# A change to a kernel

A Trainium2 kernel in raw Bass. Each change is traced through the code before it is run; then its result is given, and at the end why.

## The inputs

The reference program's inputs, by name, type and shape:

~~~text
L0_attn_query: float32 [32, 256, 128]
L0_attn_W_qkv: float32 [384, 128]
L0_attn_b_qkv: float32 [384]
L0_attn_W_out: float32 [128, 128]
L0_attn_b_out: float32 [128]
L0_attn_quantum_weights: float32 [4, 8, 8]
L0_attn_photonic_phases: float32 [16, 128]
L0_attn_entanglement_gates: float32 [3, 8, 4]
L0_attn_superposition_logits: float32 [4]
L0_ffn_w_gate: int32 [384, 128]
L0_ffn_w_up: int32 [384, 128]
L0_ffn_w_down: int32 [128, 384]
L1_attn_Wq: float32 [128, 128]
L1_attn_Wk: float32 [128, 128]
L1_attn_Wv: float32 [128, 128]
L1_attn_Wo: float32 [128, 128]
L1_ffn_Wg: float32 [8, 128]
L1_ffn_W1: float32 [8, 128, 512]
L1_ffn_b1: float32 [8, 512]
L1_ffn_W2: float32 [8, 512, 128]
L1_ffn_b2: float32 [8, 128]
~~~

## The kernel

This version passes the check below. Parts that the changes do not touch are left out, as marked.

~~~python
from contextlib import ExitStack
import concourse.bass as bass
from concourse import mybir
F32 = mybir.dt.float32
BF16 = mybir.dt.bfloat16
U32 = mybir.dt.uint32
I32 = mybir.dt.int32
ALU = mybir.AluOpType
ACT = mybir.ActivationFunctionType
AX = mybir.AxisListType.X
P = 128
T = 2
E = 128
NH, HD = 8, 16
NC = 4
DEPTH = 3
GW = (NH - 1) * HD
HID = 384
NCH = HID // P
H1N, DK = 16, 8
NPAIR = H1N // 2
NX, CAP, FF = 8, 64, 512
NF = FF // P
GRP = 8
EPS = 1e-5
SIGN = 0x80000000
MASKED = -1e30
TWO_PI = 6.283185307179586
PI_HALF = TWO_PI / 4
TURN_HI = 6.28125
TURN_LO = TWO_PI - TURN_HI
ROUND = 12582912.0
ARENA = 28768
DVE_A_STEPS = 35
DVE_B_STEPS = 34
POOL_ORDER = "A1B1A2B1A4B3A10B1"
ACT_ORDER = "A1B1A1B3A2B3A1B9A1B2A1B1A1B3A1B2A1B2"
PE_ORDER = "A1B1A1B35A3B1A1B1A1B1A1B2A3B2A1"
DVE_ORDER = "A3B3A1B1A3B9A1B1A4B1A4B1A8B14A25B2A1B5A2B5A1"
def build(nc, A, out):
    x_in = A["L0_attn_query"]
    B = x_in.shape[0]
    ROWS = min(P, B * NX)
    HALVES = B * NX // ROWS
    NG = B // GRP
    assert B % GRP == 0 and ROWS * HALVES == B * NX
    ctx = ExitStack()
    with ctx:
        def sb(name, shape, dt=F32):
            return ctx.enter_context(nc.sbuf_tensor(name, shape, dt))
        def psum(name, shape, dt=F32):
            return ctx.enter_context(nc.psum_tensor(name, shape, dt))
        sems = {}
        def S(name):
            if name not in sems:
                sems[name] = ctx.enter_context(nc.semaphore(name))
            return sems[name]
        arena = sb("arena", [P, ARENA])
        def carver():
            at = [0]
            def carve(name, shape, dt=F32):
                n = 1
                for s in shape[1:]:
                    n *= s
                words = n if dt != BF16 else n // 2
                a = arena[0:shape[0], at[0]:at[0] + words]
                at[0] += words
                assert at[0] <= ARENA, (name, at[0])
                if dt != F32:
                    a = a.bitcast(dt)
                names = "abcde"[:len(shape) - 1]
                return a if len(shape) == 2 else a.rearrange(
                    f"p ({' '.join(names)}) -> p {' '.join(names)}", **dict(zip(names, shape[1:])))
            return carve
        first, third = carver(), carver()
        x3_d = nc.dram_tensor("x3_scratch", (B, T * P, E), F32, kind="Internal").ap()
        xn4_d = nc.dram_tensor("xn4_scratch", (B, T * P, E), F32, kind="Internal").ap()
# ... lines 78 to 85 left out
        w1 = sb("w1", [P, NX, FF])
        w2 = sb("w2", [P, NX, NF, E])
        b1 = sb("b1", [P, NX, NF])
        b2_row = sb("b2_row", [1, NX, E])
        row = sb("row", [1, 632])
        rows = sb("rows", [P, 632])
        ones_row = sb("ones_row", [1, P])
        ident = sb("ident", [P, P])
        ident_b = sb("ident_b", [P, P], BF16)
        mask_qk = sb("mask_qk", [P, 2, P], BF16)
        mask_kq = sb("mask_kq", [P, 2, P], BF16)
        pick_head = sb("pick_head", [P, H1N, P], BF16)
        slot_ids = sb("slot_ids", [P, CAP])
        neg_half = sb("neg_half", [P, 48])
        spare = sb("spare", [P, 4])
        tiny = sb("tiny", [P, 1])
# ... lines 102 to 164 left out
        HG, VW = H1N // 2, 8 * DK + 8
# ... lines 166 to 180 left out
        gate_p_all = sb("gate_p_all", [P, T, B * NX])
        prod = first("prod", [P, T, 3, 1024])
        NWP = 3
        wprod = first("wprod", [P, NWP, 1024])
        p_exp = first("p_exp", [P, 2, 2, 384])
        slots = sb("slots", [P, T, B * NX])
        xn_pair = [third(f"xn_pair_{i}", [P, 2, T, E]) for i in range(2)]
        x3_pair = [third(f"x3_pair_{i}", [P, 2, T, E]) for i in range(2)]
        y_out = [third(f"y_out_{i}", [P, 2, T, E]) for i in range(2)]
        onehot_0 = third("onehot", [P, 2 * T * NX * CAP])
        weighted_0 = third("weighted", [P, T * NX * 2 * CAP])
        x_sel = third("x_sel", [P, NX, GRP, CAP])
        h_flat = third("h_act", [P, 2 * NF * GRP * CAP])
        h_act = h_flat.rearrange("p (a f n) -> p a f n", a=2, f=NF)
        HALF = 2 * T * NX * CAP
        onehot = [a.rearrange("p (b t n) -> p b t n", b=2, t=T) for a in (onehot_0, h_flat[:, 0:HALF])]
        weighted = [a.rearrange("p (t e n) -> p t e n", t=T, e=NX) for a in (weighted_0, h_flat[:, HALF:2 * HALF])]
        y_exp = third("y_exp", [P, NX, GRP // 2, E])
        spread_flat = third("spread", [P, GRP // 2 * T * NX * P])
        spread = spread_flat.rearrange("p (m t e n) -> p m t e n", m=GRP // 2, t=T, e=NX)
        start = carver()
        raw = start("raw", [P, 384])
        raw_out = start("raw_out", [P, 128])
# ... lines 204 to 215 left out
        choice = carver()
        g_rows = choice("g_rows", [P, HALVES, 256])
        g_left = choice("g_left", [P, HALVES, 256])
        g_mask = choice("g_mask", [P, HALVES, 256])
        g_rank = choice("g_rank", [P, HALVES, 256])
        g_one = choice("g_one", [P, 256])
        g_top = choice("g_top", [P, HALVES, 8])
        pa = psum("pa", [P, T, 512])
        pb = psum("pb", [P, 512])
        pc = psum("pc", [P, 512])
        pd = psum("pd", [P, 4, 512])
        pd_b = pd[:, :, :].bitcast(BF16)
        pc_b = pc[:, :].bitcast(BF16)
        def chain(sem, steps):
            n = [0]
            def link(eng, b, ins):
                n[0] += 1
                k = n[0]
                ins.then_inc(S(sem), 1)
                yield
                eng.wait_ge(S(sem), b * steps + k)
            return link, n
        def setup_sync(sp):
            def load(dst, src, name="w_in"):
                sp.dma_start(dst, src, allow_slow_non_contiguous=True).then_inc(S(name), 16)
            flat = lambda a, n: A[n].rearrange(a)
            load(row[:, 0:16], flat("a b -> (a b)", "L0_attn_photonic_phases")[0:15 * 129 + 1:129].rearrange("(o n) -> o n", o=1), "row_in")
# ... lines 243 to 257 left out
        W_IN = 10 * 16
        def setup_scalar_dma(act):
            act.dma_start(w1[:, :, :], A["L1_ffn_W1"].rearrange("e h f -> h e f")).then_inc(S("experts_in"), 16)
            act.dma_start(w2[:, :, :, :], A["L1_ffn_W2"].rearrange("e (c p) h -> p e c h", p=P)).then_inc(S("experts_in"), 16)
            with nc.allow_non_contiguous_dma("4096 single words, once"):
                act.dma_start(b1[:, :, :], A["L1_ffn_b1"].rearrange("e (c p) -> p e c", p=P)).then_inc(S("experts_in"), 16)
            act.dma_start(b2_row[:, :, :], A["L1_ffn_b2"].rearrange("(o e) h -> o e h", o=1)).then_inc(S("experts_in"), 16)
        EXPERTS_IN = 4 * 16
        def setup_gpsimd(g):
            def step(ins):
                ins.then_inc(S("pool_setup"), 1)
            step(g.memset(ident[:, :], 0.0))
            step(g.memset(ident_b[:, :], 0.0))
            step(g.memset(mask_qk[:, :, :], 0.0))
            step(g.memset(mask_kq[:, :, :], 0.0))
            step(g.memset(pick_head[:, :, :], 1.0))
            step(g.memset(neg_half[:, :], -0.5))
            step(g.memset(stack[:, :, :, :, :], 0.0))
            step(g.iota(slot_ids[:, :], [[1, CAP]], base=0, channel_multiplier=0, allow_small_or_imprecise_dtypes=True))
            g.wait_ge(S("pool_setup"), 8)
            for m in (ident, ident_b):
                step(g.affine_select(out=m[:, :], in_=m[:, :], compare_op=ALU.not_equal, fill=1.0, base=0,
                                     pattern=[[-1, P]], channel_multiplier=1))
            step(g.affine_select(out=mask_qk[:, :, :], in_=mask_qk[:, :, :], compare_op=ALU.is_ge, fill=MASKED, base=0,
                                 pattern=[[0, 2], [-1, P]], channel_multiplier=1))
            step(g.affine_select(out=mask_kq[:, :, :], in_=mask_kq[:, :, :], compare_op=ALU.is_ge, fill=MASKED, base=0,
                                 pattern=[[0, 2], [1, P]], channel_multiplier=-1))
            step(g.affine_select(out=pick_head[:, :, :], in_=pick_head[:, :, :], compare_op=ALU.is_ge, fill=0.0, base=0,
                                 pattern=[[-3, H1N], [0, P]], channel_multiplier=1))
            g.wait_ge(S("pool_setup"), 13)
            step(g.affine_select(out=pick_head[:, :, :], in_=pick_head[:, :, :], compare_op=ALU.is_ge, fill=0.0, base=2,
                                 pattern=[[3, H1N], [0, P]], channel_multiplier=-1))
            g.wait_ge(S("pool_setup"), 14)
        POOL_SETUP = 14
        def setup_vector(v):
            n = [0]
            def link(ins):
                n[0] += 1
                ins.then_inc(S("dve_setup"), 1)
                v.wait_ge(S("dve_setup"), n[0])
            link(v.memset(ones_row[:, :], 1.0))
# ... lines 299 to 341 left out
            link(v.tensor_reduce(tmp[:, 40:41], sl_v, AX, ALU.max))
            v.tensor_scalar(tmp[:, 44:48], sl_v, tmp[:, 40:41], None, ALU.subtract).then_inc(S("sup_off"), 1)
            v.wait_ge(S("sup_exp"), 1)
            link(v.tensor_reduce(tmp[:, 52:53], tmp[:, 48:52], AX, ALU.add))
# ... lines 346 to 351 left out
            link(v.tensor_scalar(scaled_up, raw_up.bitcast(I32), 1.0 / 127.0, None, ALU.mult))
            v.tensor_scalar(scaled_down, raw_down.bitcast(I32), 0.5 / 127.0, None, ALU.mult).then_inc(S("w_scaled"), 1)
            v.wait_ge(S("w_turned"), 1)
            link(v.tensor_copy(w_qkv_t[:, :], pd[:, 0, 0:384]))
# ... lines 356 to 362 left out
        def setup_scalar(act):
            act.wait_ge(S("angles"), 1)
            act.activation(sines, ang, ACT.Sin).then_inc(S("sines"), 1)
            act.wait_ge(S("sup_off"), 1)
            act.activation(tmp[:, 48:52], tmp[:, 44:48], ACT.Exp).then_inc(S("sup_exp"), 1)
            act.wait_ge(S("setup_done"), 1)
        def setup_tensor(pe):
            pe.wait_ge(S("row_in"), 6 * 16)
            pe.wait_ge(S("dve_setup"), 1)
            pe.matmul(pa[:, 0, 0:504], ones_row[:, :], row[:, 0:504], start=True, stop=True)
            pe.matmul(pa[:, 1, 0:128], ones_row[:, :], row[:, 504:632], start=True, stop=True).then_inc(S("rows_ps"), 1)
            pe.wait_ge(S("pool_setup"), POOL_SETUP)
            pe.wait_ge(S("w_scaled"), 1)
            for c in range(3):
                cs = slice(c * 128, c * 128 + 128)
                pe.transpose(pd[:, 0, cs], raw[:, cs], ident[:, :])
                pe.transpose(pd[:, 1, cs], scaled[:, cs], ident[:, :])
                pe.transpose(pd[:, 2, cs], scaled_up[:, cs], ident[:, :])
                pe.transpose(pd[:, 3, cs], scaled_down[:, cs], ident[:, :])
            pe.transpose(pb[:, 0:128], wout_s, ident[:, :])
            pe.transpose(pc[:, 0:NX], raw_route, ident[0:NX, 0:NX]).then_inc(S("w_turned"), 1)
            pe.wait_ge(S("setup_done"), 1)
        heads = lambda a, n=NH: a.rearrange("p (i d) -> p i d", d=HD)
        def norm_apply(v, src, mv, rstd, dst, done):
            for t in range(T):
                v.tensor_scalar(dst[:, t, :], src[:, t, :], mv[:, t, 0:1], rstd[:, t:t + 1],
                                ALU.subtract, ALU.mult).then_inc(S(done), 1)
        link_a, count_a = chain("dve_a", DVE_A_STEPS)
        link_b, count_b = chain("dve_b", DVE_B_STEPS)
        def vector_a(v, b):
            count_a[0] = 0
            L = lambda ins: link_a(v, b, ins)
# ... lines 395 to 406 left out
            v.wait_ge(S("dve_a"), b * DVE_A_STEPS + 4)
            v.tensor_scalar(var_a[:, :], mv_a[:, :, 1], EPS, None, ALU.add).then_inc(S("a_var"), 1)
            yield
            v.wait_ge(S("a_rstd"), b + 1)
# ... lines 411 to 417 left out
            yield from L(v.tensor_reduce(ssq[:, :], qkv_sq[:, :].rearrange("p (g d) -> p g d", d=HD), AX, ALU.add))
            v.tensor_scalar(ssq[:, :], ssq[:, :], 1e-24, None, ALU.max).then_inc(S("a_ssq"), 1)
            yield
            v.wait_ge(S("a_rnorm"), 2 * b + 1)
            rn = rnorm[:, :].rearrange("p (t g) -> p t g", t=T)
            q4 = qkv[:, :, :].rearrange("p t (g d) -> p t g d", d=HD)
            v.tensor_tensor(state[:, 0, :, :, :].rearrange("p t k (i d) -> p t (k i) d", d=HD), q4[:, :, 0:16, :],
                            rn[:, :, 0:16].unsqueeze(3).broadcast_to([P, T, 16, HD]), ALU.mult).then_inc(S("a_state"), 1)
            st = state[:, :, :, :, :].rearrange("p c t k n -> p c (t k) n")
            st8 = state[:, :, :, :, :].rearrange("p c t k n -> p (c t k) n")
# ... lines 428 to 512 left out
        def prod4(t, k):
            return prod[:, t, k, :].rearrange("p (i j d) -> p i j d", i=NH, d=HD)
        def over_j(a):
            return heads(a).unsqueeze(2).broadcast_to([P, NH, NH, HD])
        def over_i(a):
            return heads(a).unsqueeze(1).broadcast_to([P, NH, NH, HD])
        def vector_clip(v, b, t):
            v.wait_ge(S("a_mag"), 2 * b + t + 1)
            yield from link_a(v, b, v.tensor_scalar(mag[:, t, :], mag[:, t, :], 1e-6, 1.0, ALU.max, ALU.min))
            v.scalar_tensor_tensor(clipped[:, t, :].bitcast(U32), pa[:, t, :].bitcast(U32), SIGN,
                                   mag[:, t, :].bitcast(U32), ALU.bitwise_and, ALU.bitwise_or).then_inc(S("a_clip"), 1)
# ... lines 524 to 635 left out
        def vector_b(v, b):
            count_b[0] = 0
            L = lambda ins: link_b(v, b, ins)
# ... lines 639 to 707 left out
        def part(p, k):
            return p[:, k, :, :].rearrange("p t (h d) -> p (t h) d", d=DK)
        def put(k, first, n, step, p):
            return (stack[:, k, :, first:first + (n - 1) * step + 1:step, :],
                    part(p, k).unsqueeze(2).broadcast_to([P, T * H1N, n, DK]))
        def gpsimd_norm(g, b, n):
            g.wait_ge(S("b_var"), 3 * b + n + 1)
            g.tensor_tensor(rstd_b[:, :], var_b[:, :], neg_half[:, 0:2], ALU.pow).then_inc(S("b_rstd"), 1)
# ... lines 716 to 731 left out
        def scalar_xnt(act, b, n):
            act.wait_ge(S("b_xnt"), 3 * b + n + 1)
            act.activation(xnt_b[:, :], pc[:, 0:256], ACT.Copy).then_inc(S("b_xnts"), 1)
        def scalar_b(act, b):
# ... lines 736 to 771 left out
            act.activation(max_t[:, 0:256], pc_b[:, 768:1024], ACT.Copy)
            act.activation(max_t[:, 256:384], pc_b[:, 896:1024], ACT.Copy).then_inc(S("b_mts"), 1)
            for h in range(NPAIR):
                s = h % 2
# ... lines 776 to 781 left out
            act.wait_ge(S("b_pv"), 8 * b + 8)
            act.activation(o_raw[0:VW, :], pc[0:VW, :], ACT.Copy).then_inc(S("b_oraw"), 1)
            yield
            act.wait_ge(S("b_ot"), b + 1)
            act.activation(o_t[:, :], pd[:, 0, 0:256], ACT.Copy).then_inc(S("b_ots"), 1)
            yield
            scalar_xnt(act, b, 2)
# ... lines 789 to 792 left out
        def tensor_xnt(pe, b, n):
            pe.wait_ge(S("b_xn"), 6 * b + 2 * n + 2)
            pe.transpose(pc[:, 0:128], xn_b[:, 0, :], ident[:, :])
            pe.transpose(pc[:, 128:256], xn_b[:, 1, :], ident[:, :]).then_inc(S("b_xnt"), 1)
            yield
            pe.wait_ge(S("b_xnts"), 3 * b + n + 1)
        def tensor_b(pe, b):
# ... lines 800 to 831 left out
            def qk(k, h, t0, n=1):
                lo = 64 * (h % 2)
                return stack_t[lo:lo + 48, k, h // 2, t0 * P:(t0 + n) * P]
# ... lines 835 to 837 left out
            def on_diagonal(o):
                return o.rearrange("p (a n) -> p a n", n=P)[:, 0:3:2, :]
# ... lines 840 to 854 left out
            def scores(h2):
                if h2 >= 2:
                    pe.wait_ge(S("b_e"), 8 * b + h2 - 1)
                for h in (2 * h2, 2 * h2 + 1):
                    o = pd[:, 2 * (h2 % 2) + h % 2, :]
                    pe.matmul(on_diagonal(o), ident_b[:, :], mask_kq[:, :, :], start=True, stop=False, skip_group_check=True)
                    pe.matmul(o[:, 0:384], pick_head[:, h, :], max_t[:, :], start=False, stop=False, skip_group_check=True)
                    pe.matmul(o[:, 0:256], qk(1, h, 0), qk(0, h, 0, 2), start=False, stop=True, skip_group_check=True)
                    mm = pe.matmul(o[:, 256:384], qk(1, h, 1), qk(0, h, 1), start=False, stop=True, skip_group_check=True)
                mm.then_inc(S("b_s2"), 1)
            def values(h2):
                pe.wait_ge(S("b_e"), 8 * b + h2 + 1)
                for h in (2 * h2, 2 * h2 + 1):
                    p = p_exp[:, h2 % 2, h % 2, :]
                    g, j = divmod(h, HG)
                    v_of = lambda t: v_pad[:, 2 * t + g, j * VW:j * VW + VW]
                    o = pc[0:VW, g * 256:g * 256 + 256]
                    pe.matmul(o, v_of(0), p[:, 0:256], start=(j == 0), stop=False, skip_group_check=True)
                    mm = pe.matmul(o[:, 128:256], v_of(1), p[:, 256:384], start=False, stop=(j == HG - 1), skip_group_check=True)
                mm.then_inc(S("b_pv"), 1)
# ... lines 875 to 892 left out
            pe.transpose(pd[:, 0, 0:128], o_n[:, 0, :], ident[:, :])
            pe.transpose(pd[:, 0, 128:256], o_n[:, 1, :], ident[:, :]).then_inc(S("b_ot"), 1)
            yield
            pe.wait_ge(S("b_ots"), b + 1)
# ... lines 897 to 907 left out
        def sync_a(sp, b):
            sp.wait_ge(S("x_taken"), b)
            sp.dma_start(x_land[:, :, :], tiles(x_in[b])).then_inc(S("x_in"), 16)
        def sync_b(sp, b):
            sp.wait_ge(S("x3_ready"), b + 1)
            sp.dma_start(tiles(x3_d[b]), x3[:, :, :]).then_inc(S("x3_gone"), 16)
            sp.wait_ge(S("b_xn"), 6 * b + 6)
            sp.dma_start(tiles(xn4_d[b]), xn_b[:, :, :]).then_inc(S("xn4_gone"), 16)
        def vector_choose(v):
            n = [0]
            def link(ins):
                n[0] += 1
                ins.then_inc(S("dve_choose"), 1)
                v.wait_ge(S("dve_choose"), n[0])
            v.wait_ge(S("rows_turned"), 1)
            R = ROWS
            for h in range(HALVES):
                link(v.tensor_copy(g_rows[0:R, h, :], pd[0:R, h, 0:256]))
            link(v.memset(g_one, 1.0))
            src = g_rows
            for k in range(CAP // 8):
                for h in range(HALVES):
                    v.max(g_top[0:R, h, :], src[0:R, h, :]).then_inc(S("dve_choose"), 1)
                    n[0] += 1
                v.wait_ge(S("dve_choose"), n[0])
                for h in range(HALVES):
                    v.match_replace(g_left[0:R, h, :], g_top[0:R, h, :], src[0:R, h, :], -1.0).then_inc(S("dve_choose"), 1)
                    n[0] += 1
                v.wait_ge(S("dve_choose"), n[0])
                src = g_left
            for h in range(HALVES):
                link(v.tensor_scalar(g_mask[0:R, h, :], g_left[0:R, h, :], 0.0, None, ALU.is_lt))
                link(v.tensor_tensor_scan(g_rank[0:R, h, :], g_one[0:R, :], g_mask[0:R, h, :], 0.0, ALU.mult, ALU.add))
                link(v.tensor_tensor(g_rank[0:R, h, :], g_rank[0:R, h, :], g_mask[0:R, h, :], ALU.mult))
                link(v.tensor_scalar(g_rank[0:R, h, :], g_rank[0:R, h, :], -1.0, None, ALU.add))
            v.tensor_copy(g_top[0:R, 0, 0:1], g_one[0:R, 0:1]).then_inc(S("ranks"), 1)
            v.wait_ge(S("slots_turned"), 1)
            for t in range(T):
                for h in range(HALVES):
                    link(v.tensor_copy(slots[:, t, h * R:h * R + R], pd[:, 2 + t, h * 128:h * 128 + R]))
            v.tensor_copy(spare[:, 3:4], g_one[:, 0:1]).then_inc(S("chosen"), 1)
            v.wait_ge(S("chosen"), 1)
        def tensor_choose(pe):
            pe.wait_ge(S("b_gate"), B)
            R = ROWS
            for h in range(HALVES):
                for t in range(T):
                    mm = pe.transpose(pd[0:R, h, t * P:t * P + P], gate_p_all[:, t, h * R:h * R + R], ident[:, :])
            mm.then_inc(S("rows_turned"), 1)
            pe.wait_ge(S("ranks"), 1)
            for t in range(T):
                for h in range(HALVES):
                    mm = pe.transpose(pd[:, 2 + t, h * 128:h * 128 + R], g_rank[0:R, h, t * P:t * P + P], ident[0:R, 0:R])
            mm.then_inc(S("slots_turned"), 1)
        NM = GRP // 2
        PAIRS_FREE = {"c_sel": 3, "c_turned": 5, "c_added": 2, "out_gone_0": 1, "out_gone_1": 1}
        def load_xn(sp, g, m):
            sp.wait_ge(S("c_sel"), 2 * (g * NM + m) + 1)
            sp.dma_start(xn_pair[m % 2].rearrange("p b t e -> p (b t) e"), pairs(xn4_d, g, m)).then_inc(S(f"c_xn_in_{m % 2}"), 16)
        def load_x3(sp, g, m):
            sp.wait_ge(S("c_added"), g * NM + m + 1)
            sp.dma_start(x3_pair[m % 2].rearrange("p b t e -> p (b t) e"), pairs(x3_d, g, m)).then_inc(S(f"c_x3_in_{m % 2}"), 16)
        def store_out(sp, g, m):
            sp.wait_ge(S("c_added"), g * NM + m + 3)
            sp.dma_start(pairs(out, g, m), y_out[m % 2].rearrange("p b t e -> p (b t) e")).then_inc(S(f"out_gone_{m % 2}"), 16)
        def sync_experts(sp, g, last):
            for m in range(2, NM):
                load_xn(sp, g, m)
            load_x3(sp, g, 0)
            load_x3(sp, g, 1)
            if not last:
                load_xn(sp, g + 1, 0)
                load_xn(sp, g + 1, 1)
            for m in range(NM):
                store_out(sp, g, m)
                if m + 2 < NM:
                    load_x3(sp, g, m + 2)
        def pairs(d, g, m):
            flat = d.rearrange("b (t p) e -> p (b t) e", p=P)
            return flat[:, bass.ds(g * (GRP * T) + m * 2 * T, 2 * T), :]
        def oh(a, b):
            return a[:, b, :, :].rearrange("p t (e s) -> p t e s", s=CAP)
        def gate_columns(g, m, b):
            return bass.ds(g * (GRP * NX) + (2 * m + b) * NX, NX)
        def vector_experts(v, g):
            def make_onehot(m):
                v.wait_ge(S("c_sel"), 2 * NM * g + 2 * m + 1)
                for b in range(2):
                    where = slots[:, :, gate_columns(g, m, b)].unsqueeze(3).broadcast_to([P, T, NX, CAP])
                    v.tensor_tensor(oh(onehot[m % 2], b), slot_ids[:, :].unsqueeze(1).unsqueeze(1).broadcast_to([P, T, NX, CAP]),
                                    where, ALU.is_equal).then_inc(S("c_onehot"), 1)
            def keep_spread(m):
                for k in range(4):
                    v.wait_ge(S("c_turned"), 4 * NM * g + 4 * m + k + 6)
                    v.tensor_copy(spread_flat[:, m * 2048 + k * 512:m * 2048 + k * 512 + 512], pd[:, k, :]).then_inc(S("c_spread"), 1)
            make_onehot(0)
            for m in range(NM):
                if m + 1 < NM:
                    make_onehot(m + 1)
                keep_spread(m)
            for e in range(NX):
                v.wait_ge(S("c_y"), NX * g + e + 1)
                v.tensor_copy(y_exp[:, e, :, :].rearrange("p m n -> p (m n)"), pa[:, e % 2, :]).then_inc(S("c_yexp"), 1)
            for m in range(NM):
                v.wait_ge(S(f"c_x3_in_{m % 2}"), 16 * (NM // 2 * g + m // 2) + 16)
                v.wait_ge(S("c_scattered"), NM * g + m + 1)
                v.wait_ge(S(f"out_gone_{m % 2}"), 16 * (NM // 2 * g + m // 2) + 1)
                for b, bank in enumerate(banks(m)):
                    y = v.tensor_tensor(y_out[m % 2][:, b, :, :].rearrange("p t e -> p (t e)"),
                                        x3_pair[m % 2][:, b, :, :].rearrange("p t e -> p (t e)"), bank[:, 0:256], ALU.add)
                y.then_inc(S("c_added"), 1)
        def banks(m):
            return (pc, pb) if m % 2 == 0 else (pd[:, 0, :], pd[:, 1, :])
        def gpsimd_experts(gp, g):
            for m in range(NM):
                gp.wait_ge(S("c_turned"), 4 * NM * g + 4 * m + 1)
                for b in range(2):
                    weight = gate_p_all[:, :, gate_columns(g, m, b)].unsqueeze(3).broadcast_to([P, T, NX, CAP])
                    gp.wait_ge(S("c_onehot"), 2 * NM * g + 2 * m + b + 1)
                    gp.tensor_tensor(weighted[m % 2][:, :, :, b * CAP:b * CAP + CAP], oh(onehot[m % 2], b), weight,
                                     ALU.mult).then_inc(S("c_weighted"), 1)
        def scalar_experts(act, g):
            for m in range(NM):
                for b in range(2):
                    act.wait_ge(S("c_sel"), GRP * g + 2 * m + b + 4)
                    act.activation(x_sel[:, :, 2 * m + b, :], pa[:, b, :].rearrange("p (e s) -> p e s", s=CAP),
                                   ACT.Copy).then_inc(S("c_xsel"), 1)
            for e in range(NX):
                for f in range(NF):
                    act.wait_ge(S("c_h"), NX * NF * g + NF * e + f + 1)
                    if f == 0 and e >= 2:
                        act.wait_ge(S("c_y"), NX * g + e - 1)
                    act.activation(h_act[:, e % 2, f, :], pd[:, f, :], ACT.Gelu_apprx_tanh, bias=b1[:, e, f:f + 1])\
                        .then_inc(S("c_gelu"), 1)
        def tensor_experts(pe, g):
            for m in range(NM):
                pe.wait_ge(S(f"c_xn_in_{m % 2}"), 16 * (NM // 2 * g + m // 2) + 16)
                pe.wait_ge(S("c_onehot"), 2 * NM * g + 2 * m + 2)
                for b in range(2):
                    if m:
                        pe.wait_ge(S("c_xsel"), GRP * g + 2 * m + b - 1)
                    for t in range(T):
                        mm = pe.matmul(pa[:, b, :], xn_pair[m % 2][:, b, t, :], onehot[m % 2][:, b, t, :],
                                       start=(t == 0), stop=(t == T - 1))
                    mm.then_inc(S("c_sel"), 1)
                pe.wait_ge(S("c_weighted"), 2 * NM * g + 2 * m + 2)
                if m:
                    pe.wait_ge(S("c_spread"), 4 * NM * g + 4 * m)
                else:
                    pe.wait_ge(S("c_added"), NM * g + 2)
                for k in range(4):
                    for j in range(4):
                        t, e = divmod(4 * k + j, NX)
                        mm = pe.transpose(pd[:, k, j * P:j * P + P], weighted[m % 2][:, t, e, :], ident[:, :])
                    mm.then_inc(S("c_turned"), 1)
            pe.wait_ge(S("c_xsel"), GRP * g + GRP)
            pe.wait_ge(S("c_spread"), 4 * NM * g + 4 * NM)
            def up(e):
                for f in range(NF):
                    if e:
                        pe.wait_ge(S("c_gelu"), NX * NF * g + NF * (e - 1) + f + 1)
                    pe.matmul(pd[:, f, :], w1[:, e, f * P:f * P + P], x_sel[:, e, :, :].rearrange("p b s -> p (b s)"),
                              start=True, stop=True).then_inc(S("c_h"), 1)
            def down(e):
                pe.wait_ge(S("c_gelu"), NX * NF * g + NF * e + NF)
                if e >= 2:
                    pe.wait_ge(S("c_yexp"), NX * g + e - 1)
                for m in range(NM):
                    o = pa[:, e % 2, m * E:m * E + E]
                    pe.matmul(o, ones_row[:, :], b2_row[:, e, :], start=True, stop=False)
                    for f in range(NF):
                        mm = pe.matmul(o, h_act[:, e % 2, f, m * P:m * P + P], w2[:, e, f, :], start=False, stop=(f == NF - 1))
                mm.then_inc(S("c_y"), 1)
            for e in range(NX + 1):
                if e < NX:
                    up(e)
                if e:
                    down(e - 1)
            pe.wait_ge(S("c_yexp"), NX * g + NX)
            for m in range(NM):
                pe.wait_ge(S("c_added"), NM * g + m + 1)
                for t in range(T):
                    for e in range(NX):
                        for b, bank in enumerate(banks(m)):
                            lo = b * CAP
                            mm = pe.matmul(bank[:, t * E:t * E + E], spread[lo:lo + CAP, m, t, e, :],
                                           y_exp[lo:lo + CAP, e, m, :], start=(e == 0), stop=(e == NX - 1))
                mm.then_inc(S("c_scattered"), 1)
        def pieces_of(order):
            runs = order.replace("A", " A").replace("B", " B").split()
            return "".join(r[0] * int(r[1:]) for r in runs)
        def both(stage_a, stage_b, eng, b, order):
            run = {"A": stage_a(eng, b), "B": stage_b(eng, b - 1)}
            for s in pieces_of(order):
                next(run[s])
            assert all(next(r, None) is None for r in run.values())
        def alone(stage, eng, b):
            for _ in stage(eng, b):
                pass
        def sequences(stage_a, stage_b, eng, order):
            alone(stage_a, eng, 0)
            with eng.Fori(1, B) as b:
                both(stage_a, stage_b, eng, b, order)
            alone(stage_b, eng, B - 1)
        block = ctx.enter_context(nc.Block())
        @block.sync
        def _(sp):
            setup_sync(sp)
            sp.dma_start(x_land[:, :, :], tiles(x_in[0])).then_inc(S("x_in"), 16)
            with sp.Fori(1, B) as b:
                sync_a(sp, b)
                sync_b(sp, b - 1)
            sync_b(sp, B - 1)
            sp.wait_ge(S("x3_gone"), 16 * B + 1)
            sp.wait_ge(S("xn4_gone"), 16 * B + 1)
            sp.wait_ge(S("chosen"), 1)
            load_xn(sp, 0, 0)
            load_xn(sp, 0, 1)
            if NG > 1:
                with sp.Fori(0, NG - 1) as g:
                    sync_experts(sp, g, False)
            sync_experts(sp, NG - 1, True)
            for i in range(2):
                sp.wait_ge(S(f"out_gone_{i}"), 16 * (NM // 2) * NG + 1)
        @block.gpsimd
        def _(g):
            setup_gpsimd(g)
            sequences(gpsimd_a, gpsimd_b, g, POOL_ORDER)
            g.wait_ge(S("chosen"), 1)
            with g.Fori(0, NG) as group:
                gpsimd_experts(g, group)
        @block.scalar
        def _(act):
            setup_scalar_dma(act)
            setup_scalar(act)
            act.wait_ge(S("pool_setup"), POOL_SETUP)
            sequences(scalar_a, scalar_b, act, ACT_ORDER)
            act.wait_ge(S("experts_in"), EXPERTS_IN)
            with act.Fori(0, NG) as g:
                scalar_experts(act, g)
        @block.tensor
        def _(pe):
            setup_tensor(pe)
            sequences(tensor_a, tensor_b, pe, PE_ORDER)
            tensor_choose(pe)
            pe.wait_ge(S("experts_in"), EXPERTS_IN)
            with pe.Fori(0, NG) as g:
                tensor_experts(pe, g)
        @block.vector
        def _(v):
            setup_vector(v)
            for name in ("x3_gone", "xn4_gone"):
                v.sem_inc(S(name), 1)
            for name, count in PAIRS_FREE.items():
                v.sem_inc(S(name), count)
            v.wait_ge(S("pool_setup"), POOL_SETUP)
            sequences(vector_a, vector_b, v, DVE_ORDER)
            vector_choose(v)
            with v.Fori(0, NG) as g:
                vector_experts(v, g)
_INS = ["L0_attn_query", "L0_attn_W_qkv", "L0_attn_b_qkv", "L0_attn_W_out", "L0_attn_b_out",
# ... lines 1169 to 1172 left out
def kernel(**inputs):
# ... lines 1174 to 1179 left out
    for name in _INS:
        a = _np.ascontiguousarray(inputs[name])
        arrays[f"in_{name}"] = a
        args[name] = nc.dram_tensor(f"in_{name}", a.shape, _mybir.dt.from_np(a.dtype), kind="ExternalInput").ap()
    shape = inputs["L0_attn_query"].shape
    out = nc.dram_tensor("out_x", shape, _mybir.dt.float32, kind="ExternalOutput").ap()
# ... lines 1186 to 1189 left out
~~~

## The check

Each version is built for the chip and then run in the instruction-level simulator with its race detector on. The run must end, and the outputs must be finite and agree with the reference within bounds. A version can fail by a data race, a semaphore race, a deadlock, NaN or inf, wrong values, a read of memory that it has not written, or a refusal by the build. The simulator fills memory that was never written with NaN and refuses most reads of bytes that still belong to an earlier tile. The race detector takes semaphore waits and drains, with what follows from them, as order. Queue order serves between TensorE's matmuls and transposes, except in the row-tile case below; on another engine it does not order a compute instruction's write after an earlier compute instruction's read, whatever the distance. It also counts as data races, when nothing orders them, two engines on one PSUM bank and 32-partition quadrant, reads included; two matmuls from different row tiles of one tiling mode into one bank and quadrant; and two Pool instructions in which different Q7 cores both read or both write the same 16 partitions, the cores being counted from each operand's start partition. A wait on an engine's compute instruction covers its earlier compute instructions. Most reads of SBUF or PSUM bytes last written under another tensor's name are refused, padding included.

## Change 1, to the kernel above

~~~diff
--- before.py
+++ after.py
@@ -86,7 +86,7 @@
         w1 = sb("w1", [P, NX, FF])
         w2 = sb("w2", [P, NX, NF, E])
         b1 = sb("b1", [P, NX, NF])
-        b2_row = sb("b2_row", [1, NX, E])
+        b2_row = sb("b2_row", [1, NX * E])
         row = sb("row", [1, 632])
         rows = sb("rows", [P, 632])
         ones_row = sb("ones_row", [1, P])
@@ -95,7 +95,6 @@
         mask_qk = sb("mask_qk", [P, 2, P], BF16)
         mask_kq = sb("mask_kq", [P, 2, P], BF16)
         pick_head = sb("pick_head", [P, H1N, P], BF16)
-        slot_ids = sb("slot_ids", [P, CAP])
         neg_half = sb("neg_half", [P, 48])
         spare = sb("spare", [P, 4])
         tiny = sb("tiny", [P, 1])
@@ -183,21 +182,19 @@
         NWP = 3
         wprod = first("wprod", [P, NWP, 1024])
         p_exp = first("p_exp", [P, 2, 2, 384])
-        slots = sb("slots", [P, T, B * NX])
-        xn_pair = [third(f"xn_pair_{i}", [P, 2, T, E]) for i in range(2)]
+        x_rows = [third(f"x_rows_{i}", [P, NX, E]) for i in range(2)]
         x3_pair = [third(f"x3_pair_{i}", [P, 2, T, E]) for i in range(2)]
         y_out = [third(f"y_out_{i}", [P, 2, T, E]) for i in range(2)]
-        onehot_0 = third("onehot", [P, 2 * T * NX * CAP])
-        weighted_0 = third("weighted", [P, T * NX * 2 * CAP])
         x_sel = third("x_sel", [P, NX, GRP, CAP])
-        h_flat = third("h_act", [P, 2 * NF * GRP * CAP])
-        h_act = h_flat.rearrange("p (a f n) -> p a f n", a=2, f=NF)
-        HALF = 2 * T * NX * CAP
-        onehot = [a.rearrange("p (b t n) -> p b t n", b=2, t=T) for a in (onehot_0, h_flat[:, 0:HALF])]
-        weighted = [a.rearrange("p (t e n) -> p t e n", t=T, e=NX) for a in (weighted_0, h_flat[:, HALF:2 * HALF])]
+        h_act = third("h_act", [P, 2, NF, GRP * CAP])
         y_exp = third("y_exp", [P, NX, GRP // 2, E])
-        spread_flat = third("spread", [P, GRP // 2 * T * NX * P])
-        spread = spread_flat.rearrange("p (m t e n) -> p m t e n", m=GRP // 2, t=T, e=NX)
+        spread = third("spread", [P, GRP // 2, NX, T * P])
+        b2_all = third("b2_all", [P, NX, E])
+        token_ids = third("token_ids", [P, T * P])
+        row_of_batch = third("row_of_batch", [P, B // 2, NX])
+        chosen_at = third("chosen_at", [P, B // 2 * NX])
+        chosen_row = third("chosen_row", [P, B // 2 * NX], U32)
+        chosen_gate = third("chosen_gate", [P, B // 2 * NX])
         start = carver()
         raw = start("raw", [P, 384])
         raw_out = start("raw_out", [P, 128])
@@ -216,10 +213,9 @@
         choice = carver()
         g_rows = choice("g_rows", [P, HALVES, 256])
         g_left = choice("g_left", [P, HALVES, 256])
-        g_mask = choice("g_mask", [P, HALVES, 256])
-        g_rank = choice("g_rank", [P, HALVES, 256])
-        g_one = choice("g_one", [P, 256])
-        g_top = choice("g_top", [P, HALVES, 8])
+        g_val = choice("g_val", [P, HALVES, CAP])
+        g_at = choice("g_at", [P, HALVES, CAP], U32)
+        g_twice = choice("g_twice", [P, HALVES, 2, 2 * CAP])
         pa = psum("pa", [P, T, 512])
         pb = psum("pb", [P, 512])
         pc = psum("pc", [P, 512])
@@ -261,7 +257,7 @@
             act.dma_start(w2[:, :, :, :], A["L1_ffn_W2"].rearrange("e (c p) h -> p e c h", p=P)).then_inc(S("experts_in"), 16)
             with nc.allow_non_contiguous_dma("4096 single words, once"):
                 act.dma_start(b1[:, :, :], A["L1_ffn_b1"].rearrange("e (c p) -> p e c", p=P)).then_inc(S("experts_in"), 16)
-            act.dma_start(b2_row[:, :, :], A["L1_ffn_b2"].rearrange("(o e) h -> o e h", o=1)).then_inc(S("experts_in"), 16)
+            act.dma_start(b2_row[:, :], A["L1_ffn_b2"].rearrange("(o e) h -> o (e h)", o=1)).then_inc(S("experts_in"), 16)
         EXPERTS_IN = 4 * 16
         def setup_gpsimd(g):
             def step(ins):
@@ -273,8 +269,7 @@
             step(g.memset(pick_head[:, :, :], 1.0))
             step(g.memset(neg_half[:, :], -0.5))
             step(g.memset(stack[:, :, :, :, :], 0.0))
-            step(g.iota(slot_ids[:, :], [[1, CAP]], base=0, channel_multiplier=0, allow_small_or_imprecise_dtypes=True))
-            g.wait_ge(S("pool_setup"), 8)
+            g.wait_ge(S("pool_setup"), 7)
             for m in (ident, ident_b):
                 step(g.affine_select(out=m[:, :], in_=m[:, :], compare_op=ALU.not_equal, fill=1.0, base=0,
                                      pattern=[[-1, P]], channel_multiplier=1))
@@ -284,11 +279,11 @@
                                  pattern=[[0, 2], [1, P]], channel_multiplier=-1))
             step(g.affine_select(out=pick_head[:, :, :], in_=pick_head[:, :, :], compare_op=ALU.is_ge, fill=0.0, base=0,
                                  pattern=[[-3, H1N], [0, P]], channel_multiplier=1))
-            g.wait_ge(S("pool_setup"), 13)
+            g.wait_ge(S("pool_setup"), 12)
             step(g.affine_select(out=pick_head[:, :, :], in_=pick_head[:, :, :], compare_op=ALU.is_ge, fill=0.0, base=2,
                                  pattern=[[3, H1N], [0, P]], channel_multiplier=-1))
-            g.wait_ge(S("pool_setup"), 14)
-        POOL_SETUP = 14
+            g.wait_ge(S("pool_setup"), 13)
+        POOL_SETUP = 13
         def setup_vector(v):
             n = [0]
             def link(ins):
@@ -923,30 +918,39 @@
             R = ROWS
             for h in range(HALVES):
                 link(v.tensor_copy(g_rows[0:R, h, :], pd[0:R, h, 0:256]))
-            link(v.memset(g_one, 1.0))
             src = g_rows
             for k in range(CAP // 8):
+                top = slice(8 * k, 8 * k + 8)
                 for h in range(HALVES):
-                    v.max(g_top[0:R, h, :], src[0:R, h, :]).then_inc(S("dve_choose"), 1)
+                    v.max(g_val[0:R, h, top], src[0:R, h, :]).then_inc(S("dve_choose"), 1)
                     n[0] += 1
                 v.wait_ge(S("dve_choose"), n[0])
                 for h in range(HALVES):
-                    v.match_replace(g_left[0:R, h, :], g_top[0:R, h, :], src[0:R, h, :], -1.0).then_inc(S("dve_choose"), 1)
+                    v.max_index(g_at[0:R, h, top], g_val[0:R, h, top], src[0:R, h, :]).then_inc(S("dve_choose"), 1)
+                    n[0] += 1
+                v.wait_ge(S("dve_choose"), n[0])
+                for h in range(HALVES):
+                    v.match_replace(g_left[0:R, h, :], g_val[0:R, h, top], src[0:R, h, :], -1.0).then_inc(S("dve_choose"), 1)
                     n[0] += 1
                 v.wait_ge(S("dve_choose"), n[0])
                 src = g_left
             for h in range(HALVES):
-                link(v.tensor_scalar(g_mask[0:R, h, :], g_left[0:R, h, :], 0.0, None, ALU.is_lt))
-                link(v.tensor_tensor_scan(g_rank[0:R, h, :], g_one[0:R, :], g_mask[0:R, h, :], 0.0, ALU.mult, ALU.add))
-                link(v.tensor_tensor(g_rank[0:R, h, :], g_rank[0:R, h, :], g_mask[0:R, h, :], ALU.mult))
-                link(v.tensor_scalar(g_rank[0:R, h, :], g_rank[0:R, h, :], -1.0, None, ALU.add))
-            v.tensor_copy(g_top[0:R, 0, 0:1], g_one[0:R, 0:1]).then_inc(S("ranks"), 1)
-            v.wait_ge(S("slots_turned"), 1)
-            for t in range(T):
-                for h in range(HALVES):
-                    link(v.tensor_copy(slots[:, t, h * R:h * R + R], pd[:, 2 + t, h * 128:h * 128 + R]))
-            v.tensor_copy(spare[:, 3:4], g_one[:, 0:1]).then_inc(S("chosen"), 1)
-            v.wait_ge(S("chosen"), 1)
+                for kind, got in enumerate((g_at, g_val)):
+                    v.tensor_copy(g_twice[0:R, h, kind, :].rearrange("p (b s) -> p b s", b=2),
+                                  got[0:R, h, :].unsqueeze(1).broadcast_to([R, 2, CAP])).then_inc(S("listed"), 1)
+            v.wait_ge(S("lists_turned"), 1)
+            for kind, dst in enumerate((chosen_at, chosen_gate)):
+                for odd in range(2):
+                    half = slice(odd * CAP, odd * CAP + CAP)
+                    link(v.tensor_copy(dst[half, :].rearrange("p (m e) -> p m e", e=NX),
+                                       pd[half, 2 + kind, 0:B * NX].rearrange("p (m b e) -> p m b e", b=2, e=NX)[:, :, odd, :]))
+            v.wait_ge(S("numbers"), 3)
+            v.tensor_tensor(chosen_row[:, :], chosen_at[:, :], row_of_batch[:, :, :].rearrange("p m e -> p (m e)"),
+                            ALU.add).then_inc(S("chosen"), 1)
+            v.wait_ge(S("b2_turned"), 1)
+            for i in range(2):
+                v.tensor_copy(b2_all[:, i * 4:i * 4 + 4, :].rearrange("p e h -> p (e h)"), pa[:, i, :]).then_inc(S("b2_spread"), 1)
+            v.wait_ge(S("b2_spread"), 2)
         def tensor_choose(pe):
             pe.wait_ge(S("b_gate"), B)
             R = ROWS
@@ -954,30 +958,27 @@
                 for t in range(T):
                     mm = pe.transpose(pd[0:R, h, t * P:t * P + P], gate_p_all[:, t, h * R:h * R + R], ident[:, :])
             mm.then_inc(S("rows_turned"), 1)
-            pe.wait_ge(S("ranks"), 1)
-            for t in range(T):
+            pe.wait_ge(S("x1_ready"), B)
+            pe.wait_ge(S("experts_in"), EXPERTS_IN)
+            for i in range(2):
+                mm = pe.matmul(pa[:, i, :], ones_row[:, :], b2_row[:, i * 512:i * 512 + 512], start=True, stop=True)
+            mm.then_inc(S("b2_turned"), 1)
+            pe.wait_ge(S("listed"), 2 * HALVES)
+            for kind in range(2):
                 for h in range(HALVES):
-                    mm = pe.transpose(pd[:, 2 + t, h * 128:h * 128 + R], g_rank[0:R, h, t * P:t * P + P], ident[0:R, 0:R])
-            mm.then_inc(S("slots_turned"), 1)
+                    mm = pe.transpose(pd[:, 2 + kind, h * 128:h * 128 + R], g_twice[0:R, h, kind, :], ident[0:R, 0:R])
+            mm.then_inc(S("lists_turned"), 1)
         NM = GRP // 2
-        PAIRS_FREE = {"c_sel": 3, "c_turned": 5, "c_added": 2, "out_gone_0": 1, "out_gone_1": 1}
-        def load_xn(sp, g, m):
-            sp.wait_ge(S("c_sel"), 2 * (g * NM + m) + 1)
-            sp.dma_start(xn_pair[m % 2].rearrange("p b t e -> p (b t) e"), pairs(xn4_d, g, m)).then_inc(S(f"c_xn_in_{m % 2}"), 16)
+        PAIRS_FREE = {"c_added": 2, "out_gone_0": 1, "out_gone_1": 1}
         def load_x3(sp, g, m):
             sp.wait_ge(S("c_added"), g * NM + m + 1)
             sp.dma_start(x3_pair[m % 2].rearrange("p b t e -> p (b t) e"), pairs(x3_d, g, m)).then_inc(S(f"c_x3_in_{m % 2}"), 16)
         def store_out(sp, g, m):
             sp.wait_ge(S("c_added"), g * NM + m + 3)
             sp.dma_start(pairs(out, g, m), y_out[m % 2].rearrange("p b t e -> p (b t) e")).then_inc(S(f"out_gone_{m % 2}"), 16)
-        def sync_experts(sp, g, last):
-            for m in range(2, NM):
-                load_xn(sp, g, m)
+        def sync_experts(sp, g):
             load_x3(sp, g, 0)
             load_x3(sp, g, 1)
-            if not last:
-                load_xn(sp, g + 1, 0)
-                load_xn(sp, g + 1, 1)
             for m in range(NM):
                 store_out(sp, g, m)
                 if m + 2 < NM:
@@ -985,29 +986,34 @@
         def pairs(d, g, m):
             flat = d.rearrange("b (t p) e -> p (b t) e", p=P)
             return flat[:, bass.ds(g * (GRP * T) + m * 2 * T, 2 * T), :]
-        def oh(a, b):
-            return a[:, b, :, :].rearrange("p t (e s) -> p t e s", s=CAP)
-        def gate_columns(g, m, b):
-            return bass.ds(g * (GRP * NX) + (2 * m + b) * NX, NX)
+        def gpsimd_numbers(gp):
+            gp.wait_ge(S("b_gate"), B)
+            gp.iota(token_ids[:, :], [[1, T * P]], base=0, channel_multiplier=0, allow_small_or_imprecise_dtypes=True)\
+                .then_inc(S("numbers"), 1)
+            for odd in range(2):
+                half = slice(odd * CAP, odd * CAP + CAP)
+                gp.wait_ge(S("numbers"), odd + 1)
+                gp.iota(row_of_batch[half, :, :], [[2 * T * P, B // 2], [0, NX]], base=odd * T * P, channel_multiplier=0,
+                        allow_small_or_imprecise_dtypes=True).then_inc(S("numbers"), 1)
+        def gpsimd_gather(gp, k):
+            m = k % NM
+            if k >= 2:
+                gp.wait_ge(S("c_turned"), 2 * (k - 2) + 2)
+            for e in range(NX):
+                c = k * NX + e
+                gp.indirect_dma_start(x_rows[m % 2][:, e, :], None, xn4_d.rearrange("b n e -> (b n) e"),
+                                      bass.IndirectOffsetOnAxis(ap=chosen_row[:, c:c + 1], axis=0)).then_inc(S(f"c_rows_in_{m % 2}"), 16)
         def vector_experts(v, g):
-            def make_onehot(m):
-                v.wait_ge(S("c_sel"), 2 * NM * g + 2 * m + 1)
-                for b in range(2):
-                    where = slots[:, :, gate_columns(g, m, b)].unsqueeze(3).broadcast_to([P, T, NX, CAP])
-                    v.tensor_tensor(oh(onehot[m % 2], b), slot_ids[:, :].unsqueeze(1).unsqueeze(1).broadcast_to([P, T, NX, CAP]),
-                                    where, ALU.is_equal).then_inc(S("c_onehot"), 1)
-            def keep_spread(m):
-                for k in range(4):
-                    v.wait_ge(S("c_turned"), 4 * NM * g + 4 * m + k + 6)
-                    v.tensor_copy(spread_flat[:, m * 2048 + k * 512:m * 2048 + k * 512 + 512], pd[:, k, :]).then_inc(S("c_spread"), 1)
-            make_onehot(0)
             for m in range(NM):
-                if m + 1 < NM:
-                    make_onehot(m + 1)
-                keep_spread(m)
+                for e in range(NX):
+                    c = bass.ds(g * (NM * NX) + m * NX + e, 1)
+                    ins = v.tensor_scalar(spread[:, m, e, :], token_ids[:, :], chosen_at[:, c], chosen_gate[:, c],
+                                          ALU.is_equal, ALU.mult)
+                ins.then_inc(S("c_spread"), 1)
             for e in range(NX):
                 v.wait_ge(S("c_y"), NX * g + e + 1)
-                v.tensor_copy(y_exp[:, e, :, :].rearrange("p m n -> p (m n)"), pa[:, e % 2, :]).then_inc(S("c_yexp"), 1)
+                v.tensor_tensor(y_exp[:, e, :, :], pa[:, e % 2, :].rearrange("p (m n) -> p m n", m=NM),
+                                b2_all[:, e, :].unsqueeze(1).broadcast_to([P, NM, E]), ALU.add).then_inc(S("c_yexp"), 1)
             for m in range(NM):
                 v.wait_ge(S(f"c_x3_in_{m % 2}"), 16 * (NM // 2 * g + m // 2) + 16)
                 v.wait_ge(S("c_scattered"), NM * g + m + 1)
@@ -1018,20 +1024,14 @@
                 y.then_inc(S("c_added"), 1)
         def banks(m):
             return (pc, pb) if m % 2 == 0 else (pd[:, 0, :], pd[:, 1, :])
-        def gpsimd_experts(gp, g):
-            for m in range(NM):
-                gp.wait_ge(S("c_turned"), 4 * NM * g + 4 * m + 1)
-                for b in range(2):
-                    weight = gate_p_all[:, :, gate_columns(g, m, b)].unsqueeze(3).broadcast_to([P, T, NX, CAP])
-                    gp.wait_ge(S("c_onehot"), 2 * NM * g + 2 * m + b + 1)
-                    gp.tensor_tensor(weighted[m % 2][:, :, :, b * CAP:b * CAP + CAP], oh(onehot[m % 2], b), weight,
-                                     ALU.mult).then_inc(S("c_weighted"), 1)
+        def row_bank(m, i):
+            return pa[:, i, :] if m % 2 == 0 else pd[:, 2 + i, :]
         def scalar_experts(act, g):
             for m in range(NM):
-                for b in range(2):
-                    act.wait_ge(S("c_sel"), GRP * g + 2 * m + b + 4)
-                    act.activation(x_sel[:, :, 2 * m + b, :], pa[:, b, :].rearrange("p (e s) -> p e s", s=CAP),
-                                   ACT.Copy).then_inc(S("c_xsel"), 1)
+                for i in range(2):
+                    act.wait_ge(S("c_turned"), GRP * g + 2 * m + i + 1)
+                    act.activation(x_sel[:, 4 * i:4 * i + 4, 2 * m:2 * m + 2, :].rearrange("p e b s -> p e (b s)"),
+                                   row_bank(m, i).rearrange("p (e n) -> p e n", e=4), ACT.Copy).then_inc(S("c_xsel"), 1)
             for e in range(NX):
                 for f in range(NF):
                     act.wait_ge(S("c_h"), NX * NF * g + NF * e + f + 1)
@@ -1041,27 +1041,15 @@
                         .then_inc(S("c_gelu"), 1)
         def tensor_experts(pe, g):
             for m in range(NM):
-                pe.wait_ge(S(f"c_xn_in_{m % 2}"), 16 * (NM // 2 * g + m // 2) + 16)
-                pe.wait_ge(S("c_onehot"), 2 * NM * g + 2 * m + 2)
-                for b in range(2):
-                    if m:
-                        pe.wait_ge(S("c_xsel"), GRP * g + 2 * m + b - 1)
-                    for t in range(T):
-                        mm = pe.matmul(pa[:, b, :], xn_pair[m % 2][:, b, t, :], onehot[m % 2][:, b, t, :],
-                                       start=(t == 0), stop=(t == T - 1))
-                    mm.then_inc(S("c_sel"), 1)
-                pe.wait_ge(S("c_weighted"), 2 * NM * g + 2 * m + 2)
-                if m:
-                    pe.wait_ge(S("c_spread"), 4 * NM * g + 4 * m)
-                else:
-                    pe.wait_ge(S("c_added"), NM * g + 2)
-                for k in range(4):
-                    for j in range(4):
-                        t, e = divmod(4 * k + j, NX)
-                        mm = pe.transpose(pd[:, k, j * P:j * P + P], weighted[m % 2][:, t, e, :], ident[:, :])
+                pe.wait_ge(S(f"c_rows_in_{m % 2}"), 16 * NX * (NM // 2 * g + m // 2) + 16 * NX)
+                for i in range(2):
+                    if m >= 2:
+                        pe.wait_ge(S("c_xsel"), GRP * g + 2 * (m - 2) + i + 1)
+                    for e in range(4):
+                        mm = pe.transpose(row_bank(m, i)[:, e * P:e * P + P], x_rows[m % 2][:, 4 * i + e, :], ident[:, :])
                     mm.then_inc(S("c_turned"), 1)
             pe.wait_ge(S("c_xsel"), GRP * g + GRP)
-            pe.wait_ge(S("c_spread"), 4 * NM * g + 4 * NM)
+            pe.wait_ge(S("c_added"), NM * g + 2)
             def up(e):
                 for f in range(NF):
                     if e:
@@ -1074,9 +1062,8 @@
                     pe.wait_ge(S("c_yexp"), NX * g + e - 1)
                 for m in range(NM):
                     o = pa[:, e % 2, m * E:m * E + E]
-                    pe.matmul(o, ones_row[:, :], b2_row[:, e, :], start=True, stop=False)
                     for f in range(NF):
-                        mm = pe.matmul(o, h_act[:, e % 2, f, m * P:m * P + P], w2[:, e, f, :], start=False, stop=(f == NF - 1))
+                        mm = pe.matmul(o, h_act[:, e % 2, f, m * P:m * P + P], w2[:, e, f, :], start=(f == 0), stop=(f == NF - 1))
                 mm.then_inc(S("c_y"), 1)
             for e in range(NX + 1):
                 if e < NX:
@@ -1084,13 +1071,14 @@
                 if e:
                     down(e - 1)
             pe.wait_ge(S("c_yexp"), NX * g + NX)
+            pe.wait_ge(S("c_spread"), NM * g + NM)
             for m in range(NM):
                 pe.wait_ge(S("c_added"), NM * g + m + 1)
                 for t in range(T):
                     for e in range(NX):
                         for b, bank in enumerate(banks(m)):
                             lo = b * CAP
-                            mm = pe.matmul(bank[:, t * E:t * E + E], spread[lo:lo + CAP, m, t, e, :],
+                            mm = pe.matmul(bank[:, t * E:t * E + E], spread[lo:lo + CAP, m, e, t * P:t * P + P],
                                            y_exp[lo:lo + CAP, e, m, :], start=(e == 0), stop=(e == NX - 1))
                 mm.then_inc(S("c_scattered"), 1)
         def pieces_of(order):
@@ -1121,21 +1109,19 @@
             sp.wait_ge(S("x3_gone"), 16 * B + 1)
             sp.wait_ge(S("xn4_gone"), 16 * B + 1)
             sp.wait_ge(S("chosen"), 1)
-            load_xn(sp, 0, 0)
-            load_xn(sp, 0, 1)
-            if NG > 1:
-                with sp.Fori(0, NG - 1) as g:
-                    sync_experts(sp, g, False)
-            sync_experts(sp, NG - 1, True)
+            with sp.Fori(0, NG) as g:
+                sync_experts(sp, g)
             for i in range(2):
                 sp.wait_ge(S(f"out_gone_{i}"), 16 * (NM // 2) * NG + 1)
         @block.gpsimd
         def _(g):
             setup_gpsimd(g)
             sequences(gpsimd_a, gpsimd_b, g, POOL_ORDER)
+            gpsimd_numbers(g)
             g.wait_ge(S("chosen"), 1)
-            with g.Fori(0, NG) as group:
-                gpsimd_experts(g, group)
+            g.wait_ge(S("xn4_gone"), 16 * B + 1)
+            for k in range(NG * NM):
+                gpsimd_gather(g, k)
         @block.scalar
         def _(act):
             setup_scalar_dma(act)
@@ -1150,7 +1136,7 @@
             setup_tensor(pe)
             sequences(tensor_a, tensor_b, pe, PE_ORDER)
             tensor_choose(pe)
-            pe.wait_ge(S("experts_in"), EXPERTS_IN)
+            pe.wait_ge(S("b2_spread"), 2)
             with pe.Fori(0, NG) as g:
                 tensor_experts(pe, g)
         @block.vector
~~~

### Trace

1. The diff, hunk by hunk.
 - Persistent tensors: `b2_row` becomes [1, 1024]; `slot_ids` and `slots` go.
 - `third` arena: `x_rows` replaces `xn_pair`; the one-hot and weighted buffers go; `spread` becomes [P, 4, 8, 256]; `b2_all`, `token_ids`, `row_of_batch`, `chosen_at`, `chosen_row` (U32) and `chosen_gate` are new.
 - `choice` arena: `g_val`, `g_at` (U32) and `g_twice` replace the mask, rank, one and top buffers.
 - `setup_gpsimd`: one iota fewer, with waits at 7, 12 and 13.
 - `vector_choose` and `tensor_choose`: `max_index`, duplicated lists, transposes into `pd` banks 2 and 3, bias rows through `pa`; semaphores `listed`, `lists_turned`, `numbers`, `b2_turned`, `b2_spread`.
 - Experts: indirect gathers, transposes into `pa` and `pd` 2, 3, `spread` built directly, bias added at evacuation. SP loses `load_xn`.

2. Arena size. `third` in words: 2048 + 1024 + 1024 + 4096 + 4096 + 4096 + 8192 + 1024 + 256 = 25856, plus four buffers of 4B words each. At B = 32 that is 26368, below 28768. `choice` takes 256 + 256 + 64 + 64 + 256 = 896 words per half. All are views of the one tensor `arena`, so no name changes.

3. Pool setup counts. The memsets are `ident`, `ident_b`, `mask_qk`, `mask_kq`, `pick_head`, `neg_half` and `stack`: 7. Five selects give 12, the last gives 13. Each wait equals the running total, and users read `POOL_SETUP`.

4. Selection loop. For k = 0, `max` writes `g_val[.., 0:8]` and waits; `max_index` reads it with `g_rows` and waits; `match_replace` writes `g_left` and waits. For k = 1 to 7 the source is `g_left`. Could `match_replace` overwrite `g_left` before `max_index` has read it? `v.wait_ge(S("dve_choose"), n[0])` sits between them, with every increment counted in `n`. The last trip fills columns 56 to 63, so both lists are full before being copied.

5. Lists. `g_twice` takes `g_at` (U32 converted to fp32) and `g_val`, each repeated twice along 128 columns. `listed` reaches 2·HALVES, which is what PE waits for. Each transpose is [R, 128] to [128, R] in bank 2 + kind, at columns h·128. Column b·8 + e then holds the list on partitions 0 to 63 and again on 64 to 127. The copy with `odd` takes partitions 64·odd onward and batches of that parity, giving column m·8 + e. The layout agrees with `c = k * NX + e`.

6. Row numbers. The iota on half `odd` gives 512·m + 256·odd, and `chosen_row` adds the token number. Batch 2m + odd starts at row 256·(2m + odd) of the flattened `xn4_d`, and token number t·128 + p matches both the gate transposes and `pairs`. The sums stay far below 2^24, so the fp32 add into U32 is exact. `v.wait_ge(S("numbers"), 3)` and the `link` waits order all operands.

7. Q7 cores. The iota at start partition 64 is served by other cores than those that wrote 64 to 127 for `token_ids`. The Trainium skill's GPSIMD page says consecutive Pool instructions are no barrier between cores. Here `gp.wait_ge(S("numbers"), odd + 1)` stands before each, so they are ordered, together with earlier Pool work.

8. Are arena bytes still in use when the new buffers are first written? The iotas wait for `b_gate` at B. The lines of stages A and B that place the other `first` buffers and raise `b_gate` and `x1_ready` are left out. The printed code already reuses the arena after `b_gate` through `rows_turned`, and nothing printed contradicts the added waits. `x_rows` overlies `g_twice` and its neighbours; the gather waits for `chosen`, raised after DVE waited `lists_turned`, hence after PE read `g_twice`.

9. Bias rows. PE waits `x1_ready` and `experts_in`, then writes `pa` banks 0 and 1 from `ones_row` and 512 columns of `b2_row`, one bank each. DVE waits `b2_turned` and copies both. Can an expert transpose overwrite `pa` meanwhile? `pe.wait_ge(S("b2_spread"), 2)` precedes the expert loop; it also covers DVE's earlier reads of `pd` banks.

10. Gathers. k = 0 and 1 issue at once into the two `x_rows`. For k = 2 the wait is `c_turned` ≥ 2, both transposes' increments for k = 0; for k = 5 it is 8, all of k = 3. Eight DMAs add 128 to `c_rows_in_{m % 2}`. PE for g = 0 waits 128 at m = 0 and 256 at m = 2; for g = 1, m = 0 it waits 384. The DMA page warns that in-flight transfers sharing a semaphore can fill an intermediate count. The wait here is for the full total of all eight, and k + 2 is issued only after PE consumed k, so that warning is met. The source is guarded by `xn4_gone` ≥ 16B + 1, all stores plus the one seed.

11. Transposes and copies. m = 0 uses `pa`, m = 1 `pd` 2 and 3, m = 2 `pa` again after `c_xsel` ≥ 8g + i + 1, which is ACT's copy (0, i). m = 3 waits 8g + 2 + i + 1, copy (1, i). ACT waits 8g + 2m + i + 1 on `c_turned`, matching eight increments per group. In the next group `pa` was released by `c_yexp` ≥ 8g + 8, and `pd` 2, 3 by the `c_gelu` waits in `down`. DVE may still read `pd` 0, 1 then, which are other banks. `x_sel[:, e, 2m + b, s]` receives partition b·64 + s, so h columns keep their meaning.

12. Up and down. `up(0)` rewrites `pd` 0 to 3: `c_xsel` at 8g + 8 frees 2 and 3; `c_added` ≥ 4g + 2 frees 0 and 1, since the seed is 2 and each group adds 4. With the bias matmul gone, `start=(f == 0)` opens each group, and the m groups in one bank run one after another, so clearing bits harms no open group. The DVE add takes one PSUM input and one SBUF input in [P, 4, 128] shapes; b2 is added once before gating, as before.

13. Spread. `token_ids` compared with `chosen_at`, times `chosen_gate`, gives the gate at the token's column. The scatter uses columns t·128 onward. May DVE rewrite `spread` for g + 1 while PE reads? DVE has already waited `c_scattered` up to 4g + 4. PE waits `c_spread` ≥ 4g + 4, raised once per m on the last of eight instructions. Row halves b = 0 and 1 write separate banks, so row tiles do not meet in one bank.

14. Removed waits. `c_sel`, `c_onehot` and `c_weighted` lose both sides together, and `PAIRS_FREE` loses the seeds of `c_sel` and `c_turned`, whose counts above start at zero. SP group g + 1 loads `x3_pair[0]` at `c_added` ≥ 4g + 5, after the add for m = 2 in group g. Stores of g wait at most for 4g + 6, reached within group g. The waits form no cycle.

15. Weighing. No printed count, bank or layout fails. The riskiest new access is the gather into `x_rows` through `chosen_row`, closed by the waits on `chosen`, `xn4_gone` and `c_turned`. Some risk stays with the unseen `x1_ready` and builder limits on the gather. The expectation is a version that passes.

Verdict before the run: it passes the check (chance of passing: 81 in 100).

### Result

The version passed the check.

## Why change 1 passed

A near version failed with a data race:

~~~text
RaceCondition: Serialization hazard (Pool instruction with Q7 core 4 writing SBUF partitions 64-79 then Pool instruction with Q7 core 0 writing SBUF partitions 64-79): the earlier instruction is Pool instruction #851 and engine Pool is only synchronized with Pool instructions through #850 when the current instruction issues; two Q7 cores both reading, or both writing, the same 16 SBUF partitions at the same time can corrupt data and hang the Pool engine (seen on trn2 hardware). Make the Pool engine wait for the earlier instruction's completion before it issues the current one.
Earlier instruction:
[cut]
~~~

From that version to this one:

~~~diff
--- before.py
+++ after.py
@@ -950,5 +950,6 @@
             v.wait_ge(S("b2_turned"), 1)
             for i in range(2):
-                link(v.tensor_copy(b2_all[:, i * 4:i * 4 + 4, :].rearrange("p e h -> p (e h)"), pa[:, i, :]))
+                v.tensor_copy(b2_all[:, i * 4:i * 4 + 4, :].rearrange("p e h -> p (e h)"), pa[:, i, :]).then_inc(S("b2_spread"), 1)
+            v.wait_ge(S("b2_spread"), 2)
         def tensor_choose(pe):
             pe.wait_ge(S("b_gate"), B)
@@ -992,4 +993,5 @@
             for odd in range(2):
                 half = slice(odd * CAP, odd * CAP + CAP)
+                gp.wait_ge(S("numbers"), odd + 1)
                 gp.iota(row_of_batch[half, :, :], [[2 * T * P, B // 2], [0, NX]], base=odd * T * P, channel_multiplier=0,
                         allow_small_or_imprecise_dtypes=True).then_inc(S("numbers"), 1)
@@ -1048,5 +1050,5 @@
                     mm.then_inc(S("c_turned"), 1)
             pe.wait_ge(S("c_xsel"), GRP * g + GRP)
-            pe.wait_ge(S("c_added"), NM * g + NM + 2)
+            pe.wait_ge(S("c_added"), NM * g + 2)
             def up(e):
                 for f in range(NF):
@@ -1135,5 +1137,5 @@
             sequences(tensor_a, tensor_b, pe, PE_ORDER)
             tensor_choose(pe)
-            pe.wait_ge(S("experts_in"), EXPERTS_IN)
+            pe.wait_ge(S("b2_spread"), 2)
             with pe.Fori(0, NG) as g:
                 tensor_experts(pe, g)
~~~

The riskiest place is `gpsimd_numbers`. Three iotas run on Pool back to back: `token_ids` from partition 0, then `row_of_batch` from partition 0, then `row_of_batch` from partition 64. Cores are counted from each operand's start partition. Core 4 therefore writes partitions 64-79 of `token_ids`, and core 0 writes partitions 64-79 in the `odd = 1` iota. The byte ranges are different buffers, so ordinary data dependence does not show the clash.

What keeps it right is `gp.wait_ge(S("numbers"), odd + 1)`. Before the `odd = 1` iota it asks for 2, so both earlier iotas have completed. The near version lacked that line. Its message names core 4, then core 0, on 64-79, with the earlier instruction #851 unsynchronized (Pool was synced only through #850). The pair is not printed by name; likely it is the `token_ids` iota and the `odd = 1` iota.

The deciding rule comes from the message: two Q7 cores must not both write the same 16 partitions at once. The GPSIMD skill page supports it: consecutive Pool instructions are no barrier between cores. The message reports this hazard from trn2 hardware; the passing version on a chip is not run.

The trace in hindsight. The forecast was right. Step 7 decided it: it saw that start partition 64 brings other cores and named the wait that orders them. Recounted: 25856 words before the four 4B buffers; `c_turned` of 8 before gather k = 5; row totals of 128, 256 and 384; the `c_added` threshold 4g + 2 on a seed of 2. Step 2 assumed B = 32 for its total, and step 8 rested on left-out lines for `b_gate`, `x1_ready` and the stage buffers. The pass settles the doubts about `x1_ready` and the builder's limits on the gather as far as the check goes.

To carry over. When a change adds Pool instructions whose operands start at different partitions, recount the Q7 cores from each start and look for a completion wait between any two whose different cores write the same 16 partitions, even when the buffers differ.
